# A change to a kernel

A Trainium2 kernel in raw Bass. Each change is traced through the code before it is run; then its result is given, and at the end why.

## The kernel

This version passes the check below. Parts that the changes do not touch are left out, as marked.

~~~python
from contextlib import ExitStack
import concourse.bass as bass
from concourse import mybir
F32 = mybir.dt.float32
F32R = mybir.dt.float32r
BF16 = mybir.dt.bfloat16
I32 = mybir.dt.int32
ALU = mybir.AluOpType
ACT = mybir.ActivationFunctionType
AX = mybir.AxisListType
P = 128
BANK = 512
# ... lines 13 to 15 left out
def wait(eng, sem, n):
    if not isinstance(n, int) or n > 0:
        eng.wait_ge(sem, n)
def xattn_moe(nc, x, ctx, Wq, Wk, Wv, Wo, bo, gate_w, gate_b, w1, b1, w3, b3, w2, b2,
              sw1, sb1, sw3, sb3, sw2, sb2, out):
    B, N, D = x.shape
    _, NK, DC = ctx.shape
    INNER = Wq.shape[1]
    DH = 64
    HEADS = INNER // DH
    E, _, H = w1.shape
    E_DVE = E // 2
    TOP = 2
    T = B * N
    NT = T // P
# ... lines 31 to 36 left out
    SCALE = DH ** -0.5
    HS = 8
# ... lines 39 to 41 left out
    NU = TOP * NT + E - 1
# ... lines 43 to 45 left out
    x2_dram = nc.dram_tensor("x2_scratch", [T, D], F32, kind="Internal").ap()
    slots_dram = nc.dram_tensor("slots_scratch", [P * NU, 2], I32, kind="Internal").ap()
    stack = ExitStack()
    with stack:
        def sb(name, shape, dt, on=stack):
            return on.enter_context(nc.sbuf_tensor(name, shape, dt))
        def sem(name):
            return stack.enter_context(nc.semaphore(name))
# ... lines 54 to 56 left out
        minus_half = sb("minus_half", [P, 1], F32)
        eps = sb("eps", [P, 1], F32)
# ... lines 59 to 76 left out
        att = ExitStack()
# ... lines 78 to 91 left out
        zeros = sb("zeros", [P, 2 * 2 * BK], F32, pre)
        pre.close()
# ... lines 94 to 99 stand in the diff
        wo_raw = sb("wo_raw", [P, NJ, D], F32, raw)
        raw.close()
# ... lines 102 to 105 left out
        ctxTh = sb("ctxTh", [P, 2, BK], F32R, pre)
        ctxTl = sb("ctxTl", [P, 2, BK], F32R, pre)
# ... lines 108 to 128 stand in the diff
        nm2 = sb("nm2", [P, 2, 1], F32, att)
        hmax = sb("hmax", [P, 2, HEADS], F32, att)
        hsum = sb("hsum", [P, 2, HEADS], F32, att)
        nmax = sb("nmax", [P, 2, HEADS - HS], F32, att)
        hinv = sb("hinv", [P, 2, HEADS], F32, att)
        att.close()
# ... lines 135 to 151 left out
        big = sb("big", [P, NU, E], F32, math)
        v32 = sb("v32", [P, 8, NT], F32, math)
        math.close()
# ... lines 155 to 161 stand in the diff
        hTh = sb("hTh", [P, H3], F32R)
        hTl = sb("hTl", [P, H3], F32R)
        yrow = sb("yrow", [P, 2, D], F32)
        early = ExitStack()
        logits = sb("logits", [P, NT, E], F32, early)
        tri = sb("tri", [P, P], BF16, early)
        ones = sb("ones", [P, P], BF16, early)
        pref = sb("pref", [P, E], F32, early)
        upto = sb("upto", [P, E, E], F32, early)
        tile128 = sb("tile128", [P, NT], F32, early)
        unit_no = sb("unit_no", [P, NU], F32, early)
        early.close()
        uv = sb("uv", [P, 2, H], F32)
        ps = stack.enter_context(nc.psum_tensor("ps", [P, 8, BANK], F32))
        def f32(ap):
            return ap.bitcast(F32)
        def sems(name):
            return [sem(name + "_even"), sem(name + "_odd")]
        def before(t):
            return 16 * (t // 2)
# ... lines 182 to 186 left out
        small_in = sem("small_in")
# ... lines 188 to 197 left out
        const_ok = sem("const_ok")
        table_out = sem("table_out")
        pads_out = sem("pads_out")
        pre_pe = sem("pre_pe")
        pre_act = sem("pre_act")
        pre_dve = sem("pre_dve")
        sw_hi = sem("sw_hi")
        sw_lo = sem("sw_lo")
        x_in = sems("x_in")
        xres_in = sems("xres_in")
        st1_ok = sem("st1_ok")
        mv1_ok = sem("mv1_ok")
        eps1_ok = sem("eps1_ok")
        rstd1_ok = sem("rstd1_ok")
        nm1_ok = sem("nm1_ok")
        xn_ok = sem("xn_ok")
        T_ok = sem("T_ok")
        xTh_ok = sem("xTh_ok")
        xTl_ok = sem("xTl_ok")
        S_ok = sem("S_ok")
        max_ok = sem("max_ok")
        nmax_ok = sem("nmax_ok")
        sub_ok = sem("sub_ok")
        exp_ok = sem("exp_ok")
        sum_ok = sem("sum_ok")
        inv_ok = sem("inv_ok")
        norm_ok = sem("norm_ok")
        PT_ok = sem("PT_ok")
        pTh_ok = sem("pTh_ok")
        pTl_ok = sem("pTl_ok")
        O_ok = sem("O_ok")
        xb_ok = sem("xb_ok")
        x2_ok = sem("x2_ok")
        x2_out = sems("x2_out")
        st2_ok = sem("st2_ok")
        mv2_ok = sem("mv2_ok")
        eps2_ok = sem("eps2_ok")
        rstd2_ok = sem("rstd2_ok")
        nm2_ok = sem("nm2_ok")
        xn2_ok = sem("xn2_ok")
        xn2_out = sems("xn2_out")
        T2_ok = sem("T2_ok")
        xn2T_ok = sem("xn2T_ok")
        R_ok = sem("R_ok")
        lg_ok = sem("lg_ok")
# ... lines 243 to 253 left out
        waited_dve = sem("waited_dve")
# ... lines 255 to 260 left out
        class Unit:
            def __init__(self, name):
                self.row_in = sems(name + "_row_in")
                self.X_ok = sem(name + "_X_ok")
                self.xTh_ok = sem(name + "_xTh_ok")
                self.xTl_ok = sem(name + "_xTl_ok")
# ... lines 267 to 271 left out
                self.hTh_ok = sem(name + "_hTh_ok")
                self.hTl_ok = sem(name + "_hTl_ok")
# ... lines 274 to 286 stand in the diff
                    body(2 * k, 0, None)
                    body(2 * k + 1, 1, None)
            if extra:
                with eng.Fori(0, extra) as k:
                    body(2 * k + (s0 + 2 * skip), 0, None)
                    body(2 * k + (s0 + 2 * skip + 1), 1, k)
            with eng.Fori(s0 // 2 + skip + extra, s1 // 2) as k:
                body(2 * k, 0, None)
                body(2 * k + 1, 1, None)
            for s in range(s1, n + lag):
                body(s, s % 2, None)
        def has(t, n):
            return not isinstance(t, int) or 0 <= t < n
# ... lines 300 to 308 left out
        NPRE = len(plan)
# ... lines 310 to 316 left out
        def s_bank(p):
            return (1, 6)[p]
        block = stack.enter_context(nc.Block())
        @block.sync
        def _(sp):
# ... lines 322 to 329 left out
            sp.dma_start(ws13[:, :, H:2 * H], sw3.rearrange("(k p) h -> p k h", p=P)).then_inc(sw_in, 16)
            sp.wait_ge(raw2_zero, 1)
# ... lines 332 to 339 stand in the diff
                    wait(sp, xn_ok, t - 1)
                    sp.dma_start(xin[:, (par + 1) % 2, :], x_rows[bass.ts(t, P), :]).then_inc(x_in[(par + 1) % 2], 16)
                t = s - 5
                if has(t, NT):
                    wait(sp, xn2_ok, t + 1)
                    sp.dma_start(xn2_dram[bass.ts(t, P), :], xn2[:, (par + 1) % 2, :]).then_inc(xn2_out[(par + 1) % 2], 16)
                t = s - 4
                if has(t, NT):
                    wait(sp, x2_ok, t + 1)
                    sp.dma_start(x2_dram[bass.ts(t, P), :], x2[:, par, :]).then_inc(x2_out[par], 16)
                t = s - 2
# ... lines 351 to 357 stand in the diff
            sp.wait_ge(lg_ok, NT)
            sp.wait_ge(x2_ok, NT)
            sp.dma_start(b13[:, :, 0:H], b1.rearrange("(a e) h -> a e h", a=1).to_broadcast([P, E, H])).then_inc(b13_in, 16)
            sp.dma_start(b13[:, :, H:2 * H], b3.rearrange("(a e) h -> a e h", a=1).to_broadcast([P, E, H])).then_inc(b13_in, 16)
            def shared_step(s, par, e):
                t = s + 2
                if has(t, NT):
                    wait(sp, sh.X_ok, t - 1)
                    sp.dma_start(xrow[:, par, :], xn2_dram[bass.ts(t, P), :]).then_inc(sh.row_in[par], 16)
                t = s - 4
# ... lines 368 to 377 stand in the diff
                    sp.dma_start(w13_raw[:, one, :, H:2 * H], w3[one, :, :].rearrange("e (k p) h -> p e k h", p=P)).then_inc(raw_in, 16)
                    sp.dma_start(w2_raw[:, one, 0:KH - 1, :], w2[one, 0:(KH - 1) * P, :].rearrange("e (c p) d -> p e c d", p=P)).then_inc(raw_in, 16)
# ... lines 380 to 383 left out
            steps(sp, NT, 2, 4, shared_step, extra=E)
            sp.wait_ge(scat_out, 16 * TOP * NT)
            sp.dma_start(slots[:, :, :], slots_dram.rearrange("(p n) c -> p n c", p=P)).then_inc(slots_in, 16)
            sp.wait_ge(ro.y_out[0], before(NU + 1))
            sp.wait_ge(ro.y_out[1], before(NU))
        @block.gpsimd
        def _(pool):
            pool.memset(ident[:, :], 0.0).then_inc(id_ok, 1)
            pool.wait_ge(id_ok, 1)
            pool.affine_select(out=ident[:, :], in_=ident[:, :], compare_op=ALU.not_equal, fill=1.0, base=0,
                               pattern=[[-1, P]], channel_multiplier=1).then_inc(id_ok, 1)
            pool.memset(ws2[:, KH - 1, :], 0.0).then_inc(raw2_zero, 1)
# ... lines 396 to 416 stand in the diff
                    last = pool.tensor_tensor(low, raw, f32(high), ALU.subtract)
                last.then_inc(pre_w_lo, 1)
            pool.wait_ge(small_in, 96)
# ... lines 420 to 457 stand in the diff
            pool.wait_ge(lg_ok, NT)
            pool.memset(w2_raw[:, :, KH - 1, :], 0.0).then_inc(pad2_zero, 1)
            pool.memset(yrow[:, 0, :], 0.0).then_inc(hid_one, 1)
# ... lines 461 to 463 left out
            pool.dma_start(xn2_dram[T:T + PADS, :], yrow[:, 0, :]).then_inc(pads_out, 16)
            pool.dma_start(out[T:T + PADS, :], yrow[:, 0, :]).then_inc(pads_out, 16)
# ... lines 466 to 471 left out
            with pool.Fori(E_DVE, E) as e:
                one = bass.ds(e, 1)
                wait(pool, w_hi, 3 * e + 3)
                for k in range(KD):
                    pool.tensor_tensor(w13l[:, one, k, :], w13_raw[:, one, k, :], f32(w13h[:, one, k, :]),
                                       ALU.subtract).then_inc(w_lo_pool, 1)
                flat = [a[:, one, :, :].rearrange("p e c d -> p (e c d)") for a in (w2l, w2_raw, w2h)]
                pool.tensor_tensor(flat[0], flat[1], f32(flat[2]), ALU.subtract).then_inc(w_lo_pool, 1)
            pool.wait_ge(pads_out, 32)
            pool.wait_ge(slots_in, 16)
            pool.wait_ge(sh.X_ok, NT)
            def routed_step(s, par, _):
                t = s - 4
                if has(t, NU):
                    p = par
                    if isinstance(t, int) and t == 0:
                        for half in sh.y_out:
                            pool.wait_ge(half, before(NT))
                    wait(pool, ro.y_out[1 - p], before(t + 1))
                    pool.tensor_copy(idx_out[:, p, :], slots[:, bass.ds(t, 1), 0]).then_inc(idx_out_ok, 1)
                    wait(pool, idx_out_ok, t + 1)
                    wait(pool, ro.y_ok, t + 1)
                    pool.sem_inc(waited_pool, 1)
                    pool.indirect_dma_start(out, bass.IndirectOffsetOnAxis(ap=idx_out[:, p, :], axis=0),
                                            yrow[:, p, :], None, compute_op=ALU.add).then_inc(ro.y_out[p], 16)
                t = s + 2
                if has(t, NU):
                    p = par
                    wait(pool, ro.row_in[p], before(t))
                    pool.tensor_copy(idx_in[:, p, :], slots[:, bass.ds(t, 1), 0]).then_inc(idx_in_ok, 1)
                    wait(pool, idx_in_ok, t + 1)
                    wait(pool, ro.X_ok, t - 1)
                    pool.sem_inc(waited_pool, 1)
                    pool.indirect_dma_start(xrow[:, p, :], None, xn2_dram,
                                            bass.IndirectOffsetOnAxis(ap=idx_in[:, p, :], axis=0)).then_inc(ro.row_in[p], 16)
            steps(pool, NU, 2, 4, routed_step)
        @block.scalar
        def _(act):
            act.dma_start(bo_bc[:, :], bo.rearrange("(a d) -> a d", a=1).to_broadcast([P, D])).then_inc(small_in, 16)
            act.dma_start(gateb_bc[:, :], gate_b.rearrange("(a d) -> a d", a=1).to_broadcast([P, E])).then_inc(small_in, 16)
            for k in range(KD):
                act.dma_start(gateT[:, k, :], gate_w[:, k * P:(k + 1) * P].rearrange("e p -> p e"),
# ... lines 514 to 519 stand in the diff
            def high(kind, j):
                if j < NJ:
                    for sem_in, n in {"K": ((wk_in, 32),), "V": ((wv_in, 32),), "O": ((wo_in, 16),)}[kind]:
                        act.wait_ge(sem_in, n)
                    for out_, in_ in zip(w_pieces(kind, j, "high"), w_pieces(kind, j, "raw")):
                        last = act.activation(out_, in_, ACT.Copy)
                    last.then_inc(pre_w_hi, 1)
            for c, (kind, j, i) in enumerate(plan):
                bank = ps[:, c % 8, :]
                if kind == "C":
                    n = KC[i][1]
                    leave(c, ctxTh[0:n, i, :], ps[0:n, c % 8, 0:BK]).then_inc(pre_act, 1)
                    if i == 1:
                        high("K", 0)
                elif kind == "W":
# ... lines 535 to 538 left out
                    leave(c, wqTh[:, j % 2, :], bank[:, 0:D]).then_inc(pre_act, 1)
                elif kind == "K":
# ... lines 541 to 544 left out
                    last.then_inc(pre_act, 1)
                elif kind == "A":
                    for r in range(2):
                        last = leave(c, Ah[:, :, i, (2 * j + r) * NK:(2 * j + r + 1) * NK],
                                     bank[:, r * BK:(r + 1) * BK].rearrange("p (b n) -> p b n", b=B))
                    last.then_inc(pre_act, 1)
                elif kind == "V":
# ... lines 552 to 556 left out
                        last = leave(c, vTh[half, j % 2, :, r, :],
                                     ps[half, c % 8, 0:BK].rearrange("p (b n) -> p b n", b=B))
# ... lines 559 to 618 stand in the diff
                t = s - 4
                if has(t, n) and routed:
                    p = par
                    if isinstance(t, int) and t == 0:
                        act.wait_ge(slots_in, 16)
                        for half in sh.y_out:
                            act.wait_ge(half, before(NT))
                    wait(act, u.Y_ok, t + 1)
                    wait(act, u.y_out[p], before(t))
                    act.activation(yrow[:, p, :], ps[:, 6 + p, 0:D], ACT.Copy,
                                   scale=slots[:, bass.ds(t, 1), 1].bitcast(F32)).then_inc(u.y_ok, 1)
                t = s
                if has(t, n):
# ... lines 632 to 634 left out
                    act.activation(uxTh[:, p, :], ps[:, 0, 0:D], ACT.Copy).then_inc(u.xTh_ok, 1)
                t = s - 3
                if has(t, n):
                    wait(act, u.H_ok, t + 1)
                    wait(act, u.Y_ok, t)
                    act.activation(hTh[:, :], ps[:, 5, 0:H3], ACT.Copy).then_inc(u.hTh_ok, 1)
# ... lines 641 to 645 left out
            def shared_step(s, par, e):
                unit_step(sh, NT, s, par, False)
                if e is not None:
                    wait(act, raw_in, 80 * e + 80)
                    for k in range(KD):
                        act.activation(w13h[:, bass.ds(e, 1), k, :], w13_raw[:, bass.ds(e, 1), k, :], ACT.Copy).then_inc(w_hi, 1)
                    high, raw = [a[:, bass.ds(e, 1), :, :].rearrange("p e c d -> p (e c d)") for a in (w2h, w2_raw)]
                    act.activation(high, raw, ACT.Copy).then_inc(w_hi, 1)
            act.wait_ge(lg_ok, NT)
            act.wait_ge(hid_one, 3)
            steps(act, NT, 0, 4, shared_step, extra=E, skip=2)
# ... lines 657 to 662 stand in the diff
            for v in (vTh, vTl):
                dve.tensor_copy(v[:, :, :, :, :].rearrange("p a b r n -> p (a b r n)"), zeros[:, :]).then_inc(vT_zero, 1)
            dve.wait_ge(kT_zero, 2)
            dve.wait_ge(vT_zero, 2)
            for c, (kind, j, i) in enumerate(plan):
                bank = ps[:, c % 8, :]
                dve.wait_ge(pre_act, c + 1)
                if kind == "C":
                    n = KC[i][1]
                    last = dve.tensor_tensor(ctxTl[0:n, i, :], ps[0:n, c % 8, 0:BK], f32(ctxTh[0:n, i, :]), ALU.subtract)
# ... lines 673 to 678 left out
                elif kind == "A":
                    for r in range(2):
                        cols = slice((2 * j + r) * NK, (2 * j + r + 1) * NK)
                        last = dve.tensor_tensor(Al[:, :, i, cols],
                                                 bank[:, r * BK:(r + 1) * BK].rearrange("p (b n) -> p b n", b=B),
                                                 f32(Ah[:, :, i, cols]), ALU.subtract)
                elif kind == "V":
                    for half, r in halves:
                        last = dve.tensor_tensor(vTl[half, j % 2, :, r, :],
                                                 ps[half, c % 8, 0:BK].rearrange("p (b n) -> p b n", b=B),
                                                 f32(vTh[half, j % 2, :, r, :]), ALU.subtract)
                else:
# ... lines 691 to 782 stand in the diff
                ins.then_inc(rt, 1)
                dve.wait_ge(rt, linked[0])
            def over_e(ap):
                return ap.unsqueeze(2).to_broadcast([P, NT, E])
            dve.wait_ge(lg_ok, NT)
            dve.wait_ge(O_ok, NT)
            dve.wait_ge(const_ok, 13)
            link(dve.tensor_reduce(v32[:, 0, :], logits[:, :, :], AX.X, ALU.max))
            dve.tensor_tensor(mA[:, :, :], logits[:, :, :], over_e(v32[:, 0, :]), ALU.subtract).then_inc(rt_sub, 1)
# ... lines 792 to 807 left out
            dve.tensor_tensor(chosen[:, :, :], first[:, :, :], second[:, :, :], ALU.add).then_inc(chosen_ok, 1)
# ... lines 809 to 835 left out
            dve.scalar_tensor_tensor(out=slot[:, :, :], in0=slot_row[:, :, :], scalar=float(NU), in1=slot_col[:, :, :],
                                     op0=ALU.mult, op1=ALU.add).then_inc(slot_ok, 1)
            link(dve.tensor_tensor(big[:, :, :], unit_no[:, :].unsqueeze(2).to_broadcast([P, NU, E]),
                                   ends.unsqueeze(1).to_broadcast([P, NU, E]), ALU.is_ge))
            passed = mB[:, :, :].rearrange("p t e -> p (t e)")[:, 0:NU]
            link(dve.tensor_reduce(passed, big[:, :, :], AX.X, ALU.add))
            link(dve.tensor_scalar(expert_of[:, :], passed, float(E - 1), None, ALU.min))
            link(dve.memset(step_experts[:, :], 0))
            link(dve.tensor_copy(step_experts[:, 1:1 + NU], expert_of[:, :]))
            dve.scalar_tensor_tensor(out=step_experts[:, 4:4 + NU], in0=expert_of[:, :], scalar=float(E),
                                     in1=step_experts[:, 4:4 + NU], op0=ALU.mult, op1=ALU.add).then_inc(eid_ok, 1)
            def unit_step(u, n, s, par, routed):
                t = s - 4
# ... lines 849 to 857 stand in the diff
                    wait(dve, u.xTh_ok, t + 1)
                    wait(dve, u.UV_ok, t - 1)
                    dve.tensor_tensor(uxTl[:, p, :], ps[:, 0, 0:D], f32(uxTh[:, p, :]), ALU.subtract).then_inc(u.xTl_ok, 1)
                t = s - 3
                if has(t, n):
                    wait(dve, u.hTh_ok, t + 1)
                    wait(dve, u.Y_ok, t)
                    dve.tensor_tensor(hTl[:, :], ps[:, 5, 0:H3], f32(hTh[:, :]), ALU.subtract).then_inc(u.hTl_ok, 1)
                t = s - 1
                if has(t, n):
                    p = (par + 1) % 2
                    if routed:
                        e = dve.value_load(expert_of[0:1, bass.ds(t, 1)], min_val=0, max_val=E - 1)
                        bias = b13[:, bass.ds(e, 1), :].rearrange("p e (a h) -> p (e a) h", a=2)
                    else:
                        bias = bs13[:, :].rearrange("p (a h) -> p a h", a=2)
                    wait(dve, u.UV_ok, t + 1)
                    wait(dve, u.z_ok, t)
                    dve.tensor_tensor(uv[:, :, :], ps[:, 1 + 2 * p:3 + 2 * p, 0:H], bias, ALU.add).then_inc(u.bias_ok, 1)
                    wait(dve, u.bias_ok, t + 1)
                    wait(dve, u.H_ok, t - 1)
                    dve.tensor_tensor(hid[:, p, 0:H], uv[:, 0, :], uv[:, 1, :], ALU.mult).then_inc(u.z_ok, 1)
            def shared_step(s, par, e):
                unit_step(sh, NT, s, par, False)
                if e is not None:
                    for k in range(KD):
                        wait(dve, w_hi, 3 * e + k + 1)
                        dve.tensor_tensor(w13l[:, bass.ds(e, 1), k, :], w13_raw[:, bass.ds(e, 1), k, :],
                                          f32(w13h[:, bass.ds(e, 1), k, :]), ALU.subtract).then_inc(w_lo, 1)
# ... lines 887 to 897 left out
        def _(pe):
# ... lines 899 to 907 left out
            for c, (kind, j, i) in enumerate(plan):
                cols = slice(j * P, (j + 1) * P)
# ... lines 910 to 942 left out
            def tile_step(s, par, _):
                def scores(t, p, g):
# ... lines 945 to 1087 left out
~~~

## The check

Each version is built for the chip and then run in the instruction-level simulator with its race detector on. The run must end, and the outputs must be finite and agree with the reference within bounds. A version can fail by a data race, a semaphore race, a deadlock, NaN or inf, wrong values, a read of memory that it has not written, or a refusal by the build. The simulator fills memory that was never written with NaN and refuses most reads of bytes that still belong to an earlier tile.

## Change 1, to the kernel above

~~~diff
--- before.py
+++ after.py
@@ -94,6 +94,14 @@
         Uh = sb("Uh", [P, B, NJ, D], F32R, att)
         Ul = sb("Ul", [P, B, NJ, D], F32R, att)
         bo_bc = sb("bo_bc", [P, D], F32, att)
+        xin = sb("xin", [P, 2, D], F32, att)
+        xn = sb("xn", [P, 2, D], F32, att)
+        xTh = sb("xTh", [P, 2, D], F32R, att)
+        xTl = sb("xTl", [P, 2, D], F32R, att)
+        st1 = sb("st1", [P, 2, 6], F32, att)
+        mv1 = sb("mv1", [P, 2, 2], F32, att)
+        rs1 = sb("rs1", [P, 2, 2], F32, att)
+        nm1 = sb("nm1", [P, 2, 1], F32, att)
         pre = ExitStack()
         raw = ExitStack()
         wv_raw = sb("wv_raw", [P, 2, INNER], F32, raw)
@@ -108,21 +116,13 @@
         vTh = sb("vTh", [P, 2, B, 2, NK], F32R, pre)
         vTl = sb("vTl", [P, 2, B, 2, NK], F32R, pre)
         pre.close()
-        xin = sb("xin", [P, 2, D], F32, att)
         xres = sb("xres", [P, 2, D], F32, att)
-        xn = sb("xn", [P, 2, D], F32, att)
-        xTh = sb("xTh", [P, 2, D], F32R, att)
-        xTl = sb("xTl", [P, 2, D], F32R, att)
         prob = sb("prob", [P, 2, HK], F32, att)
         pTh = sb("pTh", [P, 2, HK], F32R, att)
         pTl = sb("pTl", [P, 2, HK], F32R, att)
         x2 = sb("x2", [P, 2, D], F32, att)
         xn2 = sb("xn2", [P, 2, D], F32, att)
         xn2T = sb("xn2T", [P, 2, D], F32, att)
-        st1 = sb("st1", [P, 2, 6], F32, att)
-        mv1 = sb("mv1", [P, 2, 2], F32, att)
-        rs1 = sb("rs1", [P, 2, 2], F32, att)
-        nm1 = sb("nm1", [P, 2, 1], F32, att)
         st2 = sb("st2", [P, 2, 6], F32, att)
         mv2 = sb("mv2", [P, 2, 2], F32, att)
         rs2 = sb("rs2", [P, 2, 2], F32, att)
@@ -155,7 +155,7 @@
         w13l = sb("w13l", [P, E, KD, 2 * H], F32R)
         b13 = sb("b13", [P, E, 2 * H], F32)
         xrow = sb("xrow", [P, 2, D], F32)
-        x2row = sb("x2row", [P, D], F32)
+        x2row = sb("x2row", [P, 2, D], F32)
         uxTh = sb("uxTh", [P, 2, D], F32R)
         uxTl = sb("uxTl", [P, 2, D], F32R)
         hid = sb("hid", [P, 2, H3], F32)
@@ -274,13 +274,13 @@
                 self.Y_ok = sem(name + "_Y_ok")
                 self.y_ok = sem(name + "_y_ok")
                 self.y_out = sems(name + "_y_out")
-                self.x2_in = sem(name + "_x2_in")
+                self.x2_in = sems(name + "_x2_in")
         sh = Unit("shared")
         ro = Unit("routed")
-        def steps(eng, n, lead, lag, body, extra=0, skip=0):
+        def steps(eng, n, lead, lag, body, extra=0, skip=0, begun=None):
             s0 = (lag + 2) // 2 * 2
             s1 = s0 + (n - lead - s0) // 2 * 2
-            for s in range(-lead, s0):
+            for s in range(-lead if begun is None else begun, s0):
                 body(s, s % 2, None)
             if skip:
                 with eng.Fori(s0 // 2, s0 // 2 + skip) as k:
@@ -332,8 +332,6 @@
             sp.dma_start(ws2[:, 0:KH - 1, :], sw2[0:(KH - 1) * P, :].rearrange("(c p) d -> p c d", p=P)).then_inc(sw_in, 16)
             sp.dma_start(ws2[0:HR, KH - 1, :], sw2[(KH - 1) * P:H, :]).then_inc(sw_in, 16)
             sp.dma_start(ws2[HR:HR + 1, KH - 1, :], sb2.rearrange("(a d) -> a d", a=1)).then_inc(sw_in, 16)
-            sp.wait_ge(pre_pe, NPRE)
-            sp.wait_ge(pre_act, NPRE)
             def tile_step(s, par, _):
                 t = s + 3
                 if has(t, NT):
@@ -351,7 +349,11 @@
                 if has(t, NT):
                     wait(sp, x2_ok, t - 1)
                     sp.dma_start(xres[:, par, :], x_rows[bass.ts(t, P), :]).then_inc(xres_in[par], 16)
-            steps(sp, NT, 3, 5, tile_step)
+            for s in range(-3, 0):
+                tile_step(s, s % 2, None)
+            sp.wait_ge(pre_pe, NPRE)
+            sp.wait_ge(pre_dve, NPRE)
+            steps(sp, NT, 3, 5, tile_step, begun=0)
             for half in xn2_out + x2_out:
                 sp.wait_ge(half, before(NT))
             sp.wait_ge(O_ok, NT)
@@ -368,10 +370,10 @@
                 if has(t, NT):
                     wait(sp, sh.y_ok, t + 1)
                     sp.dma_start(out[bass.ts(t, P), :], yrow[:, par, :]).then_inc(sh.y_out[par], 16)
-                t = s - 3
-                if has(t, NT):
-                    wait(sp, sh.y_ok, t)
-                    sp.dma_start(x2row[:, :], x2_dram[bass.ts(t, P), :]).then_inc(sh.x2_in, 16)
+                t = s - 2
+                if has(t, NT):
+                    wait(sp, sh.y_ok, t - 1)
+                    sp.dma_start(x2row[:, par, :], x2_dram[bass.ts(t, P), :]).then_inc(sh.x2_in[par], 16)
                 if e is not None:
                     one = bass.ds(e, 1)
                     sp.dma_start(w13_raw[:, one, :, 0:H], w1[one, :, :].rearrange("e (k p) h -> p e k h", p=P)).then_inc(raw_in, 16)
@@ -396,21 +398,43 @@
             pool.memset(zeros[:, :], 0.0).then_inc(zeros_ok, 1)
             pool.memset(minus_half[:, :], -0.5).then_inc(const_ok, 1)
             pool.memset(eps[:, :], LN_EPS).then_inc(const_ok, 1)
-            pool.memset(ones[:, :], 1.0).then_inc(const_ok, 1)
-            pool.memset(tri[:, :], 1.0).then_inc(const_ok, 1)
-            pool.memset(upto[:, :, :], 1.0).then_inc(const_ok, 1)
-            pool.iota(pref[:, :], pattern=[[-1, E]], base=E, channel_multiplier=0, allow_small_or_imprecise_dtypes=True).then_inc(const_ok, 1)
-            pool.iota(tile128[:, :], pattern=[[P, NT]], base=0, channel_multiplier=0, allow_small_or_imprecise_dtypes=True).then_inc(const_ok, 1)
-            pool.iota(unit_no[:, :], pattern=[[1, NU]], base=0, channel_multiplier=0, allow_small_or_imprecise_dtypes=True).then_inc(const_ok, 1)
             pool.iota(record[:, :, :, 0], pattern=[[P, NT], [0, TOP]], base=0, channel_multiplier=1).then_inc(const_ok, 1)
             pool.memset(slots[:, :, 1], 0).then_inc(const_ok, 1)
             pool.iota(slots[:, :, 0], pattern=[[0, NU]], base=T, channel_multiplier=1).then_inc(const_ok, 1)
-            pool.wait_ge(const_ok, 11)
-            pool.affine_select(out=tri[:, :], in_=tri[:, :], compare_op=ALU.is_gt, fill=0.0, base=0,
-                               pattern=[[1, P]], channel_multiplier=-1).then_inc(const_ok, 1)
-            pool.affine_select(out=upto[:, :, :], in_=upto[:, :, :], compare_op=ALU.is_ge, fill=0.0, base=0,
-                               pattern=[[1, E], [-1, E]], channel_multiplier=0).then_inc(const_ok, 1)
+            pool.wait_ge(const_ok, 5)
             pool.dma_start(slots_dram.rearrange("(p n) c -> p n c", p=P), slots[:, :, :]).then_inc(table_out, 16)
+            def tile_step(s, par, _):
+                t = s + 1
+                if has(t, NT):
+                    p = (par + 1) % 2
+                    wait(pool, mv1_ok, t + 1)
+                    wait(pool, nm1_ok, t - 1)
+                    wait(pool, xn_ok, t - 1)
+                    pool.tensor_tensor(rs1[:, p, 0:1], mv1[:, p, 1:2], eps[:, :], ALU.add).then_inc(eps1_ok, 1)
+                    wait(pool, eps1_ok, t + 1)
+                    pool.tensor_tensor(rs1[:, p, 1:2], rs1[:, p, 0:1], minus_half[:, :], ALU.pow).then_inc(rstd1_ok, 1)
+                t = s - 5
+                if has(t, NT):
+                    p = (par + 1) % 2
+                    wait(pool, mv2_ok, t + 1)
+                    wait(pool, nm2_ok, t - 1)
+                    wait(pool, xn2_ok, t - 1)
+                    pool.tensor_tensor(rs2[:, p, 0:1], mv2[:, p, 1:2], eps[:, :], ALU.add).then_inc(eps2_ok, 1)
+                    wait(pool, eps2_ok, t + 1)
+                    pool.tensor_tensor(rs2[:, p, 1:2], rs2[:, p, 0:1], minus_half[:, :], ALU.pow).then_inc(rstd2_ok, 1)
+                t = s - 2
+                if has(t, NT):
+                    p = par
+                    wait(pool, inv_ok, t + 1)
+                    heads = prob[:, p, :].rearrange("p (h k) -> p h k", k=NK)
+                    pool.tensor_tensor(heads, heads, hinv[:, p, :].unsqueeze(2).to_broadcast([P, HEADS, NK]),
+                                       ALU.mult).then_inc(norm_ok, 1)
+                t = s - 3
+                if has(t, NT):
+                    p = (par + 1) % 2
+                    wait(pool, xres_in[p], before(t) + 16)
+                    pool.tensor_tensor(xres[:, p, :], xres[:, p, :], bo_bc[:, :], ALU.add).then_inc(xb_ok, 1)
+            tile_step(-1, 1, None)
             for c, (kind, j) in enumerate(w_plan):
                 pool.wait_ge(pre_w_hi, c + 1)
                 for low, raw, high in zip(*(w_pieces(kind, j, name) for name in ("low", "raw", "high"))):
@@ -420,38 +444,18 @@
             pool.wait_ge(pre_pe, NPRE)
             pool.wait_ge(pre_act, NPRE)
             pool.wait_ge(pre_dve, NPRE)
-            def tile_step(s, par, _):
-                t = s + 1
-                if has(t, NT):
-                    p = (par + 1) % 2
-                    wait(pool, mv1_ok, t + 1)
-                    wait(pool, nm1_ok, t - 1)
-                    wait(pool, xn_ok, t - 1)
-                    pool.tensor_tensor(rs1[:, p, 0:1], mv1[:, p, 1:2], eps[:, :], ALU.add).then_inc(eps1_ok, 1)
-                    wait(pool, eps1_ok, t + 1)
-                    pool.tensor_tensor(rs1[:, p, 1:2], rs1[:, p, 0:1], minus_half[:, :], ALU.pow).then_inc(rstd1_ok, 1)
-                t = s - 5
-                if has(t, NT):
-                    p = (par + 1) % 2
-                    wait(pool, mv2_ok, t + 1)
-                    wait(pool, nm2_ok, t - 1)
-                    wait(pool, xn2_ok, t - 1)
-                    pool.tensor_tensor(rs2[:, p, 0:1], mv2[:, p, 1:2], eps[:, :], ALU.add).then_inc(eps2_ok, 1)
-                    wait(pool, eps2_ok, t + 1)
-                    pool.tensor_tensor(rs2[:, p, 1:2], rs2[:, p, 0:1], minus_half[:, :], ALU.pow).then_inc(rstd2_ok, 1)
-                t = s - 2
-                if has(t, NT):
-                    p = par
-                    wait(pool, inv_ok, t + 1)
-                    heads = prob[:, p, :].rearrange("p (h k) -> p h k", k=NK)
-                    pool.tensor_tensor(heads, heads, hinv[:, p, :].unsqueeze(2).to_broadcast([P, HEADS, NK]),
-                                       ALU.mult).then_inc(norm_ok, 1)
-                t = s - 3
-                if has(t, NT):
-                    p = (par + 1) % 2
-                    wait(pool, xres_in[p], before(t) + 16)
-                    pool.tensor_tensor(xres[:, p, :], xres[:, p, :], bo_bc[:, :], ALU.add).then_inc(xb_ok, 1)
-            steps(pool, NT, 1, 5, tile_step)
+            pool.memset(ones[:, :], 1.0).then_inc(const_ok, 1)
+            pool.memset(tri[:, :], 1.0).then_inc(const_ok, 1)
+            pool.memset(upto[:, :, :], 1.0).then_inc(const_ok, 1)
+            pool.iota(pref[:, :], pattern=[[-1, E]], base=E, channel_multiplier=0, allow_small_or_imprecise_dtypes=True).then_inc(const_ok, 1)
+            pool.iota(tile128[:, :], pattern=[[P, NT]], base=0, channel_multiplier=0, allow_small_or_imprecise_dtypes=True).then_inc(const_ok, 1)
+            pool.iota(unit_no[:, :], pattern=[[1, NU]], base=0, channel_multiplier=0, allow_small_or_imprecise_dtypes=True).then_inc(const_ok, 1)
+            pool.wait_ge(const_ok, 11)
+            pool.affine_select(out=tri[:, :], in_=tri[:, :], compare_op=ALU.is_gt, fill=0.0, base=0,
+                               pattern=[[1, P]], channel_multiplier=-1).then_inc(const_ok, 1)
+            pool.affine_select(out=upto[:, :, :], in_=upto[:, :, :], compare_op=ALU.is_ge, fill=0.0, base=0,
+                               pattern=[[1, E], [-1, E]], channel_multiplier=0).then_inc(const_ok, 1)
+            steps(pool, NT, 1, 5, tile_step, begun=0)
             for half in xn2_out + x2_out:
                 pool.wait_ge(half, before(NT))
             pool.wait_ge(O_ok, NT)
@@ -514,6 +518,54 @@
                               allow_slow_non_contiguous=True).then_inc(small_in, 16)
             act.dma_start(bs13[:, 0:H], sb1.rearrange("(a d) -> a d", a=1).to_broadcast([P, H])).then_inc(small_in, 16)
             act.dma_start(bs13[:, H:2 * H], sb3.rearrange("(a d) -> a d", a=1).to_broadcast([P, H])).then_inc(small_in, 16)
+            def tile_step(s, par, _):
+                t = s - 6
+                if has(t, NT):
+                    p = par
+                    wait(act, T2_ok, t + 1)
+                    wait(act, R_ok, t - 1)
+                    act.activation(xn2T[:, p, :], ps[:, 0, 0:D], ACT.Copy).then_inc(xn2T_ok, 1)
+                t = s - 5
+                if has(t, NT):
+                    p = (par + 1) % 2
+                    wait(act, nm2_ok, t + 1)
+                    wait(act, T2_ok, t - 1)
+                    wait(act, xn2_out[p], before(t))
+                    act.activation(xn2[:, p, :], x2[:, p, :], ACT.Identity, bias=nm2[:, p, :],
+                                   scale=rs2[:, p, 1:2]).then_inc(xn2_ok, 1)
+                t = s + 1
+                if has(t, NT):
+                    p = (par + 1) % 2
+                    wait(act, nm1_ok, t + 1)
+                    wait(act, T_ok, t - 1)
+                    act.activation(xn[:, p, :], xin[:, p, :], ACT.Identity, bias=nm1[:, p, :],
+                                   scale=rs1[:, p, 1:2]).then_inc(xn_ok, 1)
+                t = s
+                if has(t, NT):
+                    p = par
+                    wait(act, T_ok, t + 1)
+                    wait(act, S_ok, t - 1)
+                    act.activation(xTh[:, p, :], ps[:, 0, 0:D], ACT.Copy).then_inc(xTh_ok, 1)
+                t = s - 3
+                if has(t, NT):
+                    p = (par + 1) % 2
+                    wait(act, O_ok, t - 1)
+                    for h in range(2):
+                        wait(act, PT_ok, 2 * t + h + 1)
+                        act.activation(pTh[:, p, h * BANK:(h + 1) * BANK], ps[:, 3 + h, :], ACT.Copy).then_inc(pTh_ok, 1)
+                t = s - 1
+                if has(t, NT):
+                    p = (par + 1) % 2
+                    wait(act, nmax_ok, t + 1)
+                    wait(act, inv_ok, t - 1)
+                    wait(act, PT_ok, 2 * t - 2)
+                    for h in range(HS, HEADS):
+                        act.activation(prob[:, p, h * NK:(h + 1) * NK], ps[:, s_bank(p) + h // 8, h % 8 * NK:(h % 8 + 1) * NK],
+                                       ACT.Exp, bias=nmax[:, p, h - HS:h - HS + 1], scale=SCALE,
+                                       accum_out=hsum[:, p, h:h + 1])
+                    wait(act, sub_ok, t + 1)
+                    act.activation(prob[:, p, 0:HS * NK], prob[:, p, 0:HS * NK], ACT.Exp, scale=SCALE).then_inc(exp_ok, 1)
+            tile_step(-1, 1, None)
             def leave(c, out, in_):
                 act.wait_ge(pre_pe, c + 1)
                 return act.activation(out, in_, ACT.Copy)
@@ -559,60 +611,14 @@
                     last.then_inc(pre_act, 1)
                 else:
                     leave(c, Uh[:, 2 * i:2 * i + 2, j, :], bank.rearrange("p (b d) -> p b d", b=2)).then_inc(pre_act, 1)
+            act.wait_ge(pre_pe, NPRE)
+            act.wait_ge(pre_dve, NPRE)
+            act.wait_ge(small_in, 96)
+            tile_step(0, 0, None)
             act.wait_ge(sw_in, 80)
             act.activation(ws13h[:, :, :], ws13[:, :, :], ACT.Copy).then_inc(sw_hi, 1)
             act.activation(ws2h[:, :, :], ws2[:, :, :], ACT.Copy).then_inc(sw_hi, 1)
-            act.wait_ge(pre_pe, NPRE)
-            act.wait_ge(pre_dve, NPRE)
-            act.wait_ge(small_in, 96)
-            def tile_step(s, par, _):
-                t = s - 6
-                if has(t, NT):
-                    p = par
-                    wait(act, T2_ok, t + 1)
-                    wait(act, R_ok, t - 1)
-                    act.activation(xn2T[:, p, :], ps[:, 0, 0:D], ACT.Copy).then_inc(xn2T_ok, 1)
-                t = s - 5
-                if has(t, NT):
-                    p = (par + 1) % 2
-                    wait(act, nm2_ok, t + 1)
-                    wait(act, T2_ok, t - 1)
-                    wait(act, xn2_out[p], before(t))
-                    act.activation(xn2[:, p, :], x2[:, p, :], ACT.Identity, bias=nm2[:, p, :],
-                                   scale=rs2[:, p, 1:2]).then_inc(xn2_ok, 1)
-                t = s + 1
-                if has(t, NT):
-                    p = (par + 1) % 2
-                    wait(act, nm1_ok, t + 1)
-                    wait(act, T_ok, t - 1)
-                    act.activation(xn[:, p, :], xin[:, p, :], ACT.Identity, bias=nm1[:, p, :],
-                                   scale=rs1[:, p, 1:2]).then_inc(xn_ok, 1)
-                t = s
-                if has(t, NT):
-                    p = par
-                    wait(act, T_ok, t + 1)
-                    wait(act, S_ok, t - 1)
-                    act.activation(xTh[:, p, :], ps[:, 0, 0:D], ACT.Copy).then_inc(xTh_ok, 1)
-                t = s - 3
-                if has(t, NT):
-                    p = (par + 1) % 2
-                    wait(act, O_ok, t - 1)
-                    for h in range(2):
-                        wait(act, PT_ok, 2 * t + h + 1)
-                        act.activation(pTh[:, p, h * BANK:(h + 1) * BANK], ps[:, 3 + h, :], ACT.Copy).then_inc(pTh_ok, 1)
-                t = s - 1
-                if has(t, NT):
-                    p = (par + 1) % 2
-                    wait(act, nmax_ok, t + 1)
-                    wait(act, inv_ok, t - 1)
-                    wait(act, PT_ok, 2 * t - 2)
-                    for h in range(HS, HEADS):
-                        act.activation(prob[:, p, h * NK:(h + 1) * NK], ps[:, s_bank(p) + h // 8, h % 8 * NK:(h % 8 + 1) * NK],
-                                       ACT.Exp, bias=nmax[:, p, h - HS:h - HS + 1], scale=SCALE,
-                                       accum_out=hsum[:, p, h:h + 1])
-                    wait(act, sub_ok, t + 1)
-                    act.activation(prob[:, p, 0:HS * NK], prob[:, p, 0:HS * NK], ACT.Exp, scale=SCALE).then_inc(exp_ok, 1)
-            steps(act, NT, 1, 6, tile_step)
+            steps(act, NT, 1, 6, tile_step, begun=1)
             act.wait_ge(rt_sub, 1)
             act.activation(score[:, :, :], mA[:, :, :], ACT.Exp).then_inc(rt_exp, 1)
             def unit_step(u, n, s, par, routed):
@@ -657,6 +663,87 @@
             steps(act, NU, 0, 4, lambda s, par, _: unit_step(ro, NU, s, par, True))
         @block.vector
         def _(dve):
+            def heads(ap):
+                return ap.rearrange("p (h k) -> p h k", k=NK)
+            def tile_step(s, par, _):
+                t = s - 2
+                if has(t, NT):
+                    p = par
+                    wait(dve, exp_ok, t + 1)
+                    dve.tensor_reduce(hsum[:, p, 0:HS], heads(prob[:, p, 0:HS * NK]), AX.X, ALU.add).then_inc(sum_ok, 1)
+                    wait(dve, sum_ok, t + 1)
+                    wait(dve, norm_ok, t - 1)
+                    dve.reciprocal(hinv[:, p, :], hsum[:, p, :]).then_inc(inv_ok, 1)
+                t = s - 5
+                if has(t, NT):
+                    p = (par + 1) % 2
+                    wait(dve, rstd2_ok, t + 1)
+                    wait(dve, xn2_ok, t - 1)
+                    dve.scalar_tensor_tensor(out=nm2[:, p, :], in0=mv2[:, p, 0:1], scalar=-1.0, in1=rs2[:, p, 1:2],
+                                             op0=ALU.mult, op1=ALU.mult).then_inc(nm2_ok, 1)
+                t = s + 1
+                if has(t, NT):
+                    p = (par + 1) % 2
+                    wait(dve, rstd1_ok, t + 1)
+                    wait(dve, xn_ok, t - 1)
+                    dve.scalar_tensor_tensor(out=nm1[:, p, :], in0=mv1[:, p, 0:1], scalar=-1.0, in1=rs1[:, p, 1:2],
+                                             op0=ALU.mult, op1=ALU.mult).then_inc(nm1_ok, 1)
+                t = s - 6
+                if has(t, NT):
+                    wait(dve, R_ok, t + 1)
+                    dve.tensor_copy(logits[:, bass.ds(t, 1), :].rearrange("p a e -> p (a e)"), ps[:, 0, 0:E]).then_inc(lg_ok, 1)
+                t = s + 2
+                if has(t, NT):
+                    p = par
+                    wait(dve, x_in[p], before(t) + 16)
+                    dve.bn_stats(st1[:, p, :], xin[:, p, :]).then_inc(st1_ok, 1)
+                    wait(dve, st1_ok, t + 1)
+                    wait(dve, rstd1_ok, t - 1)
+                    dve.sem_inc(waited_dve, 1)
+                    dve.bn_aggr(mv1[:, p, :], st1[:, p, :]).then_inc(mv1_ok, 1)
+                t = s - 1
+                if has(t, NT):
+                    p = (par + 1) % 2
+                    wait(dve, S_ok, t + 1)
+                    scores = ps[:, s_bank(p):s_bank(p) + 2, :].rearrange("p a (h k) -> p (a h) k", k=NK)
+                    dve.tensor_reduce(hmax[:, p, :], scores, AX.X, ALU.max).then_inc(max_ok, 1)
+                    wait(dve, max_ok, t + 1)
+                    wait(dve, exp_ok, t - 1)
+                    dve.tensor_scalar(nmax[:, p, :], hmax[:, p, HS:HEADS], -SCALE, None, ALU.mult).then_inc(nmax_ok, 1)
+                    wait(dve, PT_ok, 2 * t - 2)
+                    dve.tensor_tensor(heads(prob[:, p, 0:HS * NK]), scores[:, 0:HS, :],
+                                      hmax[:, p, 0:HS].unsqueeze(2).to_broadcast([P, HS, NK]),
+                                      ALU.subtract).then_inc(sub_ok, 1)
+                t = s
+                if has(t, NT):
+                    p = par
+                    wait(dve, xTh_ok, t + 1)
+                    wait(dve, S_ok, t - 1)
+                    dve.tensor_tensor(xTl[:, p, :], ps[:, 0, 0:D], f32(xTh[:, p, :]), ALU.subtract).then_inc(xTl_ok, 1)
+                t = s - 3
+                if has(t, NT):
+                    p = (par + 1) % 2
+                    for h in range(2):
+                        cols = slice(h * BANK, (h + 1) * BANK)
+                        wait(dve, pTh_ok, 2 * t + h + 1)
+                        dve.tensor_tensor(pTl[:, p, cols], ps[:, 3 + h, :], f32(pTh[:, p, cols]),
+                                          ALU.subtract).then_inc(pTl_ok, 1)
+                t = s - 4
+                if has(t, NT):
+                    p = par
+                    wait(dve, O_ok, t + 1)
+                    wait(dve, xb_ok, t + 1)
+                    wait(dve, x2_out[p], before(t))
+                    wait(dve, xn2_ok, t - 1)
+                    dve.tensor_tensor(x2[:, p, :], ps[:, 5, 0:D], xres[:, p, :], ALU.add).then_inc(x2_ok, 1)
+                    wait(dve, x2_ok, t + 1)
+                    dve.bn_stats(st2[:, p, :], x2[:, p, :]).then_inc(st2_ok, 1)
+                    wait(dve, st2_ok, t + 1)
+                    wait(dve, rstd2_ok, t - 1)
+                    dve.sem_inc(waited_dve, 1)
+                    dve.bn_aggr(mv2[:, p, :], st2[:, p, :]).then_inc(mv2_ok, 1)
+            for s in (-2, -1):
+                tile_step(s, s % 2, None)
             dve.wait_ge(zeros_ok, 1)
             for k in (kTh, kTl):
                 dve.tensor_copy(k[:, :, :, :].rearrange("p a r n -> p (a r n)"), zeros[:, :]).then_inc(kT_zero, 1)
@@ -691,92 +778,14 @@
                     last = dve.tensor_tensor(Ul[:, 2 * i:2 * i + 2, j, :], bank.rearrange("p (b d) -> p b d", b=2),
                                              f32(Uh[:, 2 * i:2 * i + 2, j, :]), ALU.subtract)
                 last.then_inc(pre_dve, 1)
+            dve.wait_ge(pre_pe, NPRE)
+            dve.wait_ge(pre_act, NPRE)
+            tile_step(0, 0, None)
             dve.wait_ge(sw_hi, 1)
             dve.tensor_tensor(ws13l[:, :, :], ws13[:, :, :], f32(ws13h[:, :, :]), ALU.subtract).then_inc(sw_lo, 1)
             dve.wait_ge(sw_hi, 2)
             dve.tensor_tensor(ws2l[:, :, :], ws2[:, :, :], f32(ws2h[:, :, :]), ALU.subtract).then_inc(sw_lo, 1)
-            dve.wait_ge(pre_pe, NPRE)
-            dve.wait_ge(pre_act, NPRE)
-            def heads(ap):
-                return ap.rearrange("p (h k) -> p h k", k=NK)
-            def tile_step(s, par, _):
-                t = s - 2
-                if has(t, NT):
-                    p = par
-                    wait(dve, exp_ok, t + 1)
-                    dve.tensor_reduce(hsum[:, p, 0:HS], heads(prob[:, p, 0:HS * NK]), AX.X, ALU.add).then_inc(sum_ok, 1)
-                    wait(dve, sum_ok, t + 1)
-                    wait(dve, norm_ok, t - 1)
-                    dve.reciprocal(hinv[:, p, :], hsum[:, p, :]).then_inc(inv_ok, 1)
-                t = s - 5
-                if has(t, NT):
-                    p = (par + 1) % 2
-                    wait(dve, rstd2_ok, t + 1)
-                    wait(dve, xn2_ok, t - 1)
-                    dve.scalar_tensor_tensor(out=nm2[:, p, :], in0=mv2[:, p, 0:1], scalar=-1.0, in1=rs2[:, p, 1:2],
-                                             op0=ALU.mult, op1=ALU.mult).then_inc(nm2_ok, 1)
-                t = s + 1
-                if has(t, NT):
-                    p = (par + 1) % 2
-                    wait(dve, rstd1_ok, t + 1)
-                    wait(dve, xn_ok, t - 1)
-                    dve.scalar_tensor_tensor(out=nm1[:, p, :], in0=mv1[:, p, 0:1], scalar=-1.0, in1=rs1[:, p, 1:2],
-                                             op0=ALU.mult, op1=ALU.mult).then_inc(nm1_ok, 1)
-                t = s - 6
-                if has(t, NT):
-                    wait(dve, R_ok, t + 1)
-                    dve.tensor_copy(logits[:, bass.ds(t, 1), :].rearrange("p a e -> p (a e)"), ps[:, 0, 0:E]).then_inc(lg_ok, 1)
-                t = s + 2
-                if has(t, NT):
-                    p = par
-                    wait(dve, x_in[p], before(t) + 16)
-                    dve.bn_stats(st1[:, p, :], xin[:, p, :]).then_inc(st1_ok, 1)
-                    wait(dve, st1_ok, t + 1)
-                    wait(dve, rstd1_ok, t - 1)
-                    dve.sem_inc(waited_dve, 1)
-                    dve.bn_aggr(mv1[:, p, :], st1[:, p, :]).then_inc(mv1_ok, 1)
-                t = s - 1
-                if has(t, NT):
-                    p = (par + 1) % 2
-                    wait(dve, S_ok, t + 1)
-                    scores = ps[:, s_bank(p):s_bank(p) + 2, :].rearrange("p a (h k) -> p (a h) k", k=NK)
-                    dve.tensor_reduce(hmax[:, p, :], scores, AX.X, ALU.max).then_inc(max_ok, 1)
-                    wait(dve, max_ok, t + 1)
-                    wait(dve, exp_ok, t - 1)
-                    dve.tensor_scalar(nmax[:, p, :], hmax[:, p, HS:HEADS], -SCALE, None, ALU.mult).then_inc(nmax_ok, 1)
-                    wait(dve, PT_ok, 2 * t - 2)
-                    dve.tensor_tensor(heads(prob[:, p, 0:HS * NK]), scores[:, 0:HS, :],
-                                      hmax[:, p, 0:HS].unsqueeze(2).to_broadcast([P, HS, NK]),
-                                      ALU.subtract).then_inc(sub_ok, 1)
-                t = s
-                if has(t, NT):
-                    p = par
-                    wait(dve, xTh_ok, t + 1)
-                    wait(dve, S_ok, t - 1)
-                    dve.tensor_tensor(xTl[:, p, :], ps[:, 0, 0:D], f32(xTh[:, p, :]), ALU.subtract).then_inc(xTl_ok, 1)
-                t = s - 3
-                if has(t, NT):
-                    p = (par + 1) % 2
-                    for h in range(2):
-                        cols = slice(h * BANK, (h + 1) * BANK)
-                        wait(dve, pTh_ok, 2 * t + h + 1)
-                        dve.tensor_tensor(pTl[:, p, cols], ps[:, 3 + h, :], f32(pTh[:, p, cols]),
-                                          ALU.subtract).then_inc(pTl_ok, 1)
-                t = s - 4
-                if has(t, NT):
-                    p = par
-                    wait(dve, O_ok, t + 1)
-                    wait(dve, xb_ok, t + 1)
-                    wait(dve, x2_out[p], before(t))
-                    wait(dve, xn2_ok, t - 1)
-                    dve.tensor_tensor(x2[:, p, :], ps[:, 5, 0:D], xres[:, p, :], ALU.add).then_inc(x2_ok, 1)
-                    wait(dve, x2_ok, t + 1)
-                    dve.bn_stats(st2[:, p, :], x2[:, p, :]).then_inc(st2_ok, 1)
-                    wait(dve, st2_ok, t + 1)
-                    wait(dve, rstd2_ok, t - 1)
-                    dve.sem_inc(waited_dve, 1)
-                    dve.bn_aggr(mv2[:, p, :], st2[:, p, :]).then_inc(mv2_ok, 1)
-            steps(dve, NT, 2, 6, tile_step)
+            steps(dve, NT, 2, 6, tile_step, begun=1)
             linked = [0]
             def link(ins):
                 linked[0] += 1
@@ -849,9 +858,9 @@
                 if has(t, n) and not routed:
                     p = par
                     wait(dve, u.Y_ok, t + 1)
-                    wait(dve, u.x2_in, 16 * t + 16)
+                    wait(dve, u.x2_in[p], before(t) + 16)
                     wait(dve, u.y_out[p], before(t))
-                    dve.tensor_tensor(yrow[:, p, :], ps[:, 6 + p, 0:D], x2row[:, :], ALU.add).then_inc(u.y_ok, 1)
+                    dve.tensor_tensor(yrow[:, p, :], ps[:, 6 + p, 0:D], x2row[:, p, :], ALU.add).then_inc(u.y_ok, 1)
                 t = s
                 if has(t, n):
                     p = par
~~~

### Trace

**Step 1: the hunks, in order.**
- Allocation: `xin`, `xn`, `xTh`, `xTl`, `st1`, `mv1`, `rs1`, `nm1` move ahead of the second `pre` and `raw` groups in `att`.
- `x2row` becomes `[P, 2, D]`, and `x2_in` becomes a pair. `steps` gains `begun`.
- SP: tile steps -3 to -1 run before the preamble waits, and `pre_act` there becomes `pre_dve`. The `x2row` load is one step earlier, in slot `par`.
- Pool: six constants of the `early` group move behind the preamble, with `const_ok` waits of 5 and then 11. `tile_step(-1)` runs early.
- ACT: `tile_step(-1)` runs before the plan, and `tile_step(0)` before the shared-weight splits.
- DVE: steps -2 and -1 run before the zero copies, and step 0 before the shared lows. The final add reads `x2row[:, p, :]`.

**Step 2: which instructions really run early?**
SP, s=-3: t=0, slot 0. s=-2: t=1, slot 1. s=-1: t=2, slot 0, after `wait(sp, xn_ok, t - 1)`, that is 1. Its other branches have negative t.
DVE, s=-2: `bn_stats` and `bn_aggr` for t=0. s=-1: `nm1` for t=0, then statistics for t=1.
Pool, s=-1: `rs1` for t=0. ACT, s=-1: `xn` for t=0.
None of these touches PSUM, and all their buffers are in the moved group.

**Step 3: can the early chain deadlock?**
`x_in[0]` reaches 16, so DVE sets `mv1_ok` to 1. Pool sets `eps1_ok` to 1 and then `rstd1_ok` to 1. DVE sets `nm1_ok` to 1, ACT sets `xn_ok` to 1, and SP loads t=2.
SP's printed earlier wait is `raw2_zero`, which Pool signals near its start. Pool needs only `id_ok`, `const_ok` and `mv1_ok` before its step. DVE's t=1 statistics need `x_in[1]` at 16 and no later signal. The chain has no cycle.

**Step 4: the step 0 chain.**
Pool, s=0, handles t=1 after `mv1_ok` 2 and gives `rstd1_ok` 2. DVE gives `nm1_ok` 2, and then waits for `x_in[0]` at `before(2) + 16` = 32, supplied by SP's second load of slot 0. ACT gives `xn_ok` 2 and waits `T_ok` 1. DVE waits `xTh_ok` 1.
Does the shared-weight split close a cycle? In the printed code neither ACT nor DVE needs `sw_hi` or `sw_lo` for step 0. A PE wait on `sw_lo` ahead of its first transpose would matter; those PE lines are left out.

**Step 5: the loop ranges.**
SP runs -3 to -1 and then `begun=0`, up to s0=6. Pool runs -1 and then from 0, up to 6. ACT runs -1, 0 and then from 1, up to 8. DVE runs -2, -1, 0 and then from 1, up to 8. No step is lost or repeated, and the later loops start at s0 as before. Parities agree: `-3 % 2` is 1, so the slot is 0.

**Step 6: slot reuse with the early loads.**
The t=2 load overwrites `xin[0]`. `xn_ok` 1 follows the ACT read and, through `nm1`, `rs1` and `mv1`, the `bn_stats` read of t=0.
`mv1[0]` is rewritten at t=2 after `wait(dve, rstd1_ok, t - 1)`, which covers Pool's read. DVE's own `nm1` read precedes it on the strict FIFO queue, with waits on later signals between.

**Step 7: does the moved group alias preamble data?**
The second `pre` and `raw` now begin above it. The earlier `pre`, which holds `zeros`, begins where `Uh` begins. Could it reach `xin`? It would first have to cover `bo_bc`, directly below `xin`, which ACT's first DMA fills with no wait. Pool fills `zeros` near its start too, so such an overlap would already race in the passing version. Its full member list is left out.

**Step 8: do raised preamble buffers meet `early`?**
The whole-bank split `"p (b d) -> p b d", b=2` gives D=256. Four `[P,2,D]` buffers add 8192 bytes, plus 88 bytes of statistics, below `raw` and `pre`. They may now reach `ones`, `tri`, `upto`, `pref`, `tile128` and `unit_no`.
Those writes now follow Pool's waits on `pre_pe`, `pre_act` and `pre_dve` at `NPRE`. `logits` is written only at s=6. The total of `att` is unchanged while `early` rises 1024 bytes, so the two do not approach each other.

**Step 9: the constants.**
First come `minus_half`, `eps`, `record` and two on `slots`: 5, all complete before `rs1` reads `eps` and before the table DMA. Six more give 11, before both `affine_select` calls. Those two give 13, matching DVE's `wait_ge(const_ok, 13)`.

**Step 10: SP's exchanged wait.**
`xres` and the later `att` buffers reuse `raw` and `pre`. Is losing `pre_act` a hole? DVE does `dve.wait_ge(pre_act, c + 1)` before each `pre_dve` increment, so `pre_dve` at `NPRE` implies all of `pre_act`. Pool and ACT first write reused bytes in later steps, behind their own preamble waits.

**Step 11: PSUM bank 0.**
ACT formerly waited `pre_dve` before any `xn_ok`. Now `xn_ok` 1 arrives early, so PE needs its own order against the last preamble reads of bank 0. The Trainium skill's page on PSUM calls two engines on one bank and quadrant at once a collision. ACT and DVE do wait `pre_pe`, and each other, before step 0. Whether PE waits `pre_act` and `pre_dve` is in lines left out; no printed line shows a fault.

**Step 12: `x2row`.**
SP, s=2: t=0, slot 0. s=3: t=1, slot 1. s=4: t=2, slot 0, after `y_ok` 1, the read of t=0. In general `y_ok` t-1 covers the read of t-2. DVE waits `before(t) + 16`: 16, 16, 32, 32. One slot semaphore never has two loads in flight, which the Trainium skill asks for in its DMA page.
At shared step s, `sh.y_out` waits `y_ok` s-3 and the load waits the same value, so no new cycle appears. `x2_dram` is complete through the `x2_out` waits, and `att` is retired by the `xn2_out`, `x2_out`, `lg_ok`, `x2_ok` and `O_ok` waits.

**Step 13: resources and operands.**
Two semaphores are added. The final footprint grows 1 KiB and the preamble peak about 8 KiB; sizes are left out, so no total can be formed. Operands keep their engines and dtypes, and Pool still touches only SBUF.

**Step 14: weighing.**
No printed line yields a failure. The riskiest access is PE's first tile transpose into bank 0, whose guard is not printed. The riskiest printed one is Pool's relocated constants over raised preamble buffers, closed by `pool.wait_ge(pre_dve, NPRE)` and its two neighbours. The forecast is a pass, with residual risk in PE's unseen waits and in space.

Verdict before the run: it passes the check (chance of passing: 80 in 100).

### Result

The version passed the check.

## Why change 1 passed

A near version read memory that it had not written, or went out of bounds:

~~~text
RuntimeError: Attempt to read data for sbuf tensor pref (id: 104) accessed memory that's potentially conflicting with
  - vTh (line 51, 
~~~

From that version to this one:

~~~diff
--- before.py
+++ after.py
@@ -399,18 +399,8 @@
             pool.memset(minus_half[:, :], -0.5).then_inc(const_ok, 1)
             pool.memset(eps[:, :], LN_EPS).then_inc(const_ok, 1)
-            pool.memset(ones[:, :], 1.0).then_inc(const_ok, 1)
-            pool.memset(tri[:, :], 1.0).then_inc(const_ok, 1)
-            pool.memset(upto[:, :, :], 1.0).then_inc(const_ok, 1)
-            pool.iota(pref[:, :], pattern=[[-1, E]], base=E, channel_multiplier=0, allow_small_or_imprecise_dtypes=True).then_inc(const_ok, 1)
-            pool.iota(tile128[:, :], pattern=[[P, NT]], base=0, channel_multiplier=0, allow_small_or_imprecise_dtypes=True).then_inc(const_ok, 1)
-            pool.iota(unit_no[:, :], pattern=[[1, NU]], base=0, channel_multiplier=0, allow_small_or_imprecise_dtypes=True).then_inc(const_ok, 1)
             pool.iota(record[:, :, :, 0], pattern=[[P, NT], [0, TOP]], base=0, channel_multiplier=1).then_inc(const_ok, 1)
             pool.memset(slots[:, :, 1], 0).then_inc(const_ok, 1)
             pool.iota(slots[:, :, 0], pattern=[[0, NU]], base=T, channel_multiplier=1).then_inc(const_ok, 1)
-            pool.wait_ge(const_ok, 11)
-            pool.affine_select(out=tri[:, :], in_=tri[:, :], compare_op=ALU.is_gt, fill=0.0, base=0,
-                               pattern=[[1, P]], channel_multiplier=-1).then_inc(const_ok, 1)
-            pool.affine_select(out=upto[:, :, :], in_=upto[:, :, :], compare_op=ALU.is_ge, fill=0.0, base=0,
-                               pattern=[[1, E], [-1, E]], channel_multiplier=0).then_inc(const_ok, 1)
+            pool.wait_ge(const_ok, 5)
             pool.dma_start(slots_dram.rearrange("(p n) c -> p n c", p=P), slots[:, :, :]).then_inc(table_out, 16)
             def tile_step(s, par, _):
@@ -455,4 +445,15 @@
             pool.wait_ge(pre_act, NPRE)
             pool.wait_ge(pre_dve, NPRE)
+            pool.memset(ones[:, :], 1.0).then_inc(const_ok, 1)
+            pool.memset(tri[:, :], 1.0).then_inc(const_ok, 1)
+            pool.memset(upto[:, :, :], 1.0).then_inc(const_ok, 1)
+            pool.iota(pref[:, :], pattern=[[-1, E]], base=E, channel_multiplier=0, allow_small_or_imprecise_dtypes=True).then_inc(const_ok, 1)
+            pool.iota(tile128[:, :], pattern=[[P, NT]], base=0, channel_multiplier=0, allow_small_or_imprecise_dtypes=True).then_inc(const_ok, 1)
+            pool.iota(unit_no[:, :], pattern=[[1, NU]], base=0, channel_multiplier=0, allow_small_or_imprecise_dtypes=True).then_inc(const_ok, 1)
+            pool.wait_ge(const_ok, 11)
+            pool.affine_select(out=tri[:, :], in_=tri[:, :], compare_op=ALU.is_gt, fill=0.0, base=0,
+                               pattern=[[1, P]], channel_multiplier=-1).then_inc(const_ok, 1)
+            pool.affine_select(out=upto[:, :, :], in_=upto[:, :, :], compare_op=ALU.is_ge, fill=0.0, base=0,
+                               pattern=[[1, E], [-1, E]], channel_multiplier=0).then_inc(const_ok, 1)
             steps(pool, NT, 1, 5, tile_step, begun=0)
             for half in xn2_out + x2_out:
~~~

The change moves eight `att` buffers in front of the second `pre` group. With D = 256 they hold 8192 + 88 bytes, so `vTh` and the rest of that group start about 8 KiB higher. The constants allocated in `early`, such as `pref`, can then share bytes with preamble buffers.

The near version has this layout but still issues `pool.iota(pref[:, :]` near Pool's start. Its message says that the read of `pref` touched memory "potentially conflicting with" `vTh`. The likely sequence is that Pool writes `pref`, DVE and ACT then write `vTh` in the preamble, and the later read of `pref` finds bytes last written as `vTh`. The message is cut off after `vTh`, so any further tensors are unknown.

The two versions differ only in where the six constants are filled and in the `const_ok` threshold ahead of the table DMA. Here the fills follow `pool.wait_ge(pre_pe, NPRE)`, `pool.wait_ge(pre_act, NPRE)` and `pool.wait_ge(pre_dve, NPRE)`, when the preamble has finished with `vTh`. The threshold of 5 counts the fills that stay early, and 11 then covers all of them before `affine_select`. DVE's `dve.wait_ge(const_ok, 13)` still covers both selects.

The rule, from the message and the code: where two tensors share bytes, the later owner must not be filled before the earlier owner's last use of those bytes.

The trace in hindsight. The forecast was right. Step 8 decided it, by finding the raised preamble buffers under `pref` and the waits at `NPRE`; step 9 recounted 5, 11 and 13 correctly. Step 2 is false in "all their buffers are in the moved group": Pool's early step also reads `eps` and `minus_half`, which step 9 counts among the five fills complete before that step. Step 8 is false in "`logits` is written only at s=6": the first write is at s=6, and one follows for each later tile. Steps 4, 7, 11 and 13 rested on left-out lines: PE's waits, the members of the first `pre`, and the sizes. The pass settles those doubts for the checker, including space and PE's first use of bank 0; nothing was run on a chip.

To carry over. When allocations are reordered so that a temporary group moves to higher addresses, check each later-scoped buffer that is filled early, and see that its fill waits for the last use of any temporary that may now share its bytes.
